# A change to a kernel

A Trainium2 kernel in raw Bass. Each change is traced through the code before it is run; then its result is given, and at the end why.

## The inputs

From the reference program:

~~~python
kernel_name = 'mk_flamingo_gated_d1_seqx_r4_e1a205'
~~~

The reference program's inputs, by name, type and shape:

~~~text
x: float32 [128, 128, 256]
ctx_1024: float32 [128, 128, 256]
g_xattn: float32 [1]
g_ffn: float32 [1]
L0_xattn_wq: float32 [256, 256]
L0_xattn_wk: float32 [256, 256]
L0_xattn_wv: float32 [256, 256]
L0_xattn_wo_w: float32 [256, 256]
L0_xattn_wo_b: float32 [256]
L0_ffn_w_router: float32 [256, 16]
L0_ffn_w_fc: float32 [16, 256, 128]
L0_ffn_w_gate: float32 [16, 256, 128]
L0_ffn_w_proj: float32 [16, 128, 256]
~~~

## The kernel

This version passes the check below. Parts that the changes do not touch are left out, as marked.

~~~python
from contextlib import ExitStack
import numpy as np
import concourse.bass as bass
from concourse import mybir
F32 = mybir.dt.float32
F32R = mybir.dt.float32r
BF16 = mybir.dt.bfloat16
ALU = mybir.AluOpType
ACT = mybir.ActivationFunctionType
AX_X = mybir.AxisListType.X
P = 128
SEQS, SEQ, DIM = 128, 128, 256
# ... lines 13 to 15 left out
KC = DIM // P
# ... lines 17 to 27 left out
QB = SEQ // 32
def wait_for(eng, sem, value):
    if isinstance(value, int) and value <= 0:
        return
    eng.wait_ge(sem, value)
class Pair:
# ... lines 34 to 43 left out
    def par(self):
# ... lines 45 to 54 left out
    def landed(self):
        return (self.half + 1) * 16
def attention_block(nc, ctx, T, D):
    def sb(name, shape, dt=F32):
        return ctx.enter_context(nc.sbuf_tensor(name, shape, dt))
    def pb(name):
        return ctx.enter_context(nc.psum_tensor(name, [P, 512], F32))
    def sem(name):
        return ctx.enter_context(nc.semaphore(name))
    x_in_sb = sb("x_in_sb", [P, 2, 2, DIM])
# ... lines 65 to 71 stand in the diff
    tb = sb("tb", [P, DIM])
    cos = sb("cos_sb", [P, SEQ])
    sin = sb("sin_sb", [P, SEQ])
# ... lines 75 to 81 stand in the diff
    ones = sb("ones_r", [P, P], F32R)
    stats = sb("stats", [P, 2, 6])
    stats2 = sb("stats2", [P, 2, 6])
    mv = sb("mv", [P, 2, 2])
    mv2 = sb("mv2", [P, 2, 2])
# ... lines 87 to 93 stand in the diff
    xt_lo = sb("xt_lo", [P, KC, 2, SEQ], F32R)
    ct_hi = sb("ct_hi", [P, KC, 2, SEQ], F32R)
    ct_lo = sb("ct_lo", [P, KC, 2, SEQ], F32R)
    q_cos = sb("q_cos", [P, KC, 2 * SEQ])
    q_sin = sb("q_sin", [P, KC, 2 * SEQ])
# ... lines 99 to 104 stand in the diff
    q_hi = sb("q_hi", [P, 2, KC, 2, 2, SEQ], F32R)
# ... lines 106 to 114 stand in the diff
    rden = sb("rden", [P, 2, HEADS])
    att = sb("att", [P, 2, DIM])
    at_hi = sb("at_hi", [P, KC, 2, SEQ], F32R)
    at_lo = sb("at_lo", [P, KC, 2, SEQ], F32R)
    x1 = sb("x1", [P, 2, 2, DIM])
    xn2 = sb("xn2", [P, 2, 2, DIM])
    x2t = sb("x2t", [P, KC, 2, SEQ])
    lt_sb = sb("lt_sb", [64, SEQ])
    gates = T["gates"]
    logits = T["logits"]
    ST = [pb(f"ST{i}") for i in range(4)]
# ... lines 126 to 139 stand in the diff
    xr_in = [sem("xr_in0"), sem("xr_in1")]
    x1_out = [sem("x1_out0"), sem("x1_out1")]
    xn2_out = [sem("xn2_out0"), sem("xn2_out1")]
# ... lines 143 to 149 stand in the diff
            step(Pair(i, 1))
        for c in range(PAIRS - 4, PAIRS + 2):
            step(Pair(0, c))
    block = ctx.enter_context(nc.Block())
    @block.sync
    def _(sp):
# ... lines 156 to 162 stand in the diff
        sp.dma_start(gates[:, 0:1], D["g_xattn"].partition_broadcast(P)).then_inc(M["consts_in"], 16)
        sp.dma_start(gates[:, 1:2], D["g_ffn"].partition_broadcast(P)).then_inc(M["consts_in"], 16)
        half = EXPERTS * 2 * HID
        flat = T["w_in"][:]
        expert_weights = [(flat[:, k * half:(k + 1) * half].rearrange("p (e f n) -> p e f n", e=EXPERTS, f=2)[:, :, f],
                           D[name][:, k * P:(k + 1) * P].rearrange("e c n -> c e n"))
                          for k in range(KC) for f, name in enumerate(("w_gate", "w_fc"))]
# ... lines 170 to 176 stand in the diff
                    .then_inc(x_in[n.par], 16)
            n = s + 3
            if n.real:
                wait_for(sp, M["ct_lo_done"], (n - 1).n)
                sp.dma_start(c_in_sb[:, n.par:n.par + 1].rearrange("p o k b t -> p o (k b t)"),
                             D["ctx_t"][bass.ds(n.n, 1)].rearrange("o p f -> p o f")).then_inc(c_in[n.par], 16)
            n = s
            if n.real:
                wait_for(sp, M["xb_done"], (n - 1).n)
                sp.dma_start(xr_sb[:, n.par], D["x"][bass.ds(n.n * 2, 2)].rearrange("b t c -> t b c")) \
                    .then_inc(xr_in[n.par], 16)
            if s.beyond == -4:
                sp.dma_start(T["rev"][:], D["rev"]).then_inc(T["tables_in"], 16)
# ... lines 190 to 195 stand in the diff
                sp.wait_ge(M["x1_done"], (n + 1).n)
                sp.dma_start(D["x1_d"][:, bass.ds(n.n * 2, 2)], x1[:, n.par]).then_inc(x1_out[n.par], 16)
                sp.wait_ge(M["xn2_done"], (n + 1).n)
                sp.dma_start(D["xn2_d"][:, bass.ds(n.n * 2, 2)], xn2[:, n.par]).then_inc(xn2_out[n.par], 16)
        run(sp, step)
        for q in x1_out + xn2_out:
            sp.wait_ge(q, 16 * (PAIRS // 2))
    @block.gpsimd
    def _(pool):
# ... lines 205 to 208 left out
        def residual(n):
            pool.wait_ge(xr_in[n.par], n.landed())
            wait_for(pool, M["x1_done"], n.n)
            for b in range(2):
                last = pool.tensor_tensor(xb[:, b], xr_sb[:, n.par, b], tb[:], ALU.add)
            last.then_inc(M["xb_done"], 1)
        def scale_of_norm(n):
# ... lines 216 to 229 stand in the diff
                               c_in_sb[:, n.par].rearrange("p k b t -> p (k b t)"),
                               ct_hi[:].rearrange("p k b t -> p (k b t)").bitcast(F32), ALU.subtract) \
                .then_inc(M["ct_lo_done"], 1)
# ... lines 233 to 239 stand in the diff
        def key_rest(n):
            pool.wait_ge(M["k_hi_done"], (n + 1).n)
            wait_for(pool, M["scores_done"], (n - 1).n * 8)
            pool.wait_ge(M["k_rotated"], (n + 1).n)
            pool.tensor_tensor(k_lo[:, n.par].rearrange("p k b t -> p (k b t)"),
# ... lines 245 to 275 stand in the diff
            wait_for(act, M["pv_done"], (seq(n, b) - 2) * 4 + i + 1)
            act.activation(probs_t[:, b, i].rearrange("p j q -> p (j q)"), ST[i][:], ACT.Exp) \
                .then_inc(M["probs_done"], 1)
        def copy_out_t(n, b):
            act.wait_ge(M["pv_done"], seq(n, b) * 4 + 4)
            wait_for(act, M["o2_done"], seq(n, b) - 1)
            act.activation(out_t[:, b].rearrange("p i q -> p (i q)"), PO[:], ACT.Copy).then_inc(M["ot_copied"], 1)
        def input_head(n):
            wait_for(act, M["qt_done"], n.n)
            act.wait_ge(M["tx_done"], (n + 1).n)
            act.activation(xt_hi[:].rearrange("p k b t -> p (k b t)"), F0[:], ACT.Copy).then_inc(M["xt_hi_done"], 1)
        def context_head(n):
            wait_for(act, M["v_done"], n.n)
            act.wait_ge(c_in[n.par], n.landed())
            act.activation(ct_hi[:].rearrange("p k b t -> p (k b t)"),
                           c_in_sb[:, n.par].rearrange("p k b t -> p (k b t)"), ACT.Copy).then_inc(M["ct_hi_done"], 1)
# ... lines 292 to 295 left out
        def copy_logits_t(n):
            act.wait_ge(M["rt_done"], (n + 1).n)
            wait_for(act, M["lg_done"], n.n)
            act.activation(lt_sb[:], F2[0:64, 0:SEQ], ACT.Copy).then_inc(M["lt_copied"], 1)
        def copy_values(n):
            act.wait_ge(M["v_done"], (n + 1).n)
            act.wait_ge(M["setup_pool"], 2)
            wait_for(act, M["pv_done"], (n - 1).n * 8)
            act.activation(v_aug[:, n.par, :, :, 0:DK].rearrange("p b h d -> p (b h) d"),
                           F0[:].rearrange("p (h d) -> p h d", d=DK), ACT.Copy).then_inc(M["v_ready"], 1)
        def attention_head(n):
            act.wait_ge(M["at_done"], (n + 1).n)
            wait_for(act, M["wo_done"], n.n)
            act.activation(at_hi[:].rearrange("p k b t -> p (k b t)"), F2[:], ACT.Copy).then_inc(M["at_hi_done"], 1)
        def key_head(n):
            wait_for(act, M["scores_done"], (n - 1).n * 8)
# ... lines 312 to 352 stand in the diff
                act.activation(early, early, ACT.Exp).then_inc(M["soft_exp"], 1)
        run(act, step)
    @block.vector
# ... lines 356 to 368 stand in the diff
            for i in range(4):
# ... lines 370 to 389 stand in the diff
            dve.wait_ge(M["o2_done"], n.n * 2 + b + 1)
            wait_for(dve, M["at_done"], n.n)
            o2 = F2[:].rearrange("p (h d) -> p h d", d=32)
            dve.reciprocal(rden[:, b], o2[:, :, DK]).then_inc(M["rden_done"], 1)
            dve.wait_ge(M["rden_done"], n.n * 2 + b + 1)
            dve.tensor_tensor(att[:, b].rearrange("p (h d) -> p h d", d=DK), o2[:, :, 0:DK],
                              rden[:, b].rearrange("p (h o) -> p h o", o=1).broadcast_to([P, HEADS, DK]), ALU.mult) \
                .then_inc(M["att_done"], 1)
        def input_rest(n):
            dve.wait_ge(M["xt_hi_done"], (n + 1).n)
            dve.tensor_tensor(xt_lo[:].rearrange("p k b t -> p (k b t)"), F0[:],
                              xt_hi[:].rearrange("p k b t -> p (k b t)").bitcast(F32), ALU.subtract) \
                .then_inc(M["xt_lo_done"], 1)
        def scale(n, a):
            F, qc, qs = {"q": (F0, q_cos, q_sin), "k": (F1, k_cos, k_sin)}[a]
            dve.wait_ge(M[a + "t_done"], (n + 1).n)
            wait_for(dve, M[a + "_rotated"], n.n)
            for dst, table in ((qc, cos), (qs, sin)):
                last = dve.tensor_tensor(
                    dst[:].rearrange("p k (b t) -> p (k b) t", b=2),
                    F[:].rearrange("p (a t) -> p a t", t=SEQ),
                    table[:].rearrange("p (o t) -> p o t", o=1).broadcast_to([P, 4, SEQ]), ALU.mult)
            last.then_inc(M[a + "_scaled"], 1)
        def norm_stats(n):
            dve.wait_ge(x_in[n.par], n.landed())
            for b in range(2):
# ... lines 416 to 438 stand in the diff
                              at_hi[:].rearrange("p k b t -> p (k b t)").bitcast(F32), ALU.subtract) \
                .then_inc(M["at_lo_done"], 1)
        def residual(n):
            dve.wait_ge(M["wo_done"], (n + 1).n)
            dve.wait_ge(M["xb_done"], (n + 1).n)
            wait_for(dve, x1_out[n.par], (n - 2).landed())
            dve.scalar_tensor_tensor(out=x1[:, n.par].rearrange("p b c -> p (b c)"), in0=F1[:],
                                     scalar=gates[:, 2:3], in1=xb[:].rearrange("p b c -> p (b c)"),
                                     op0=ALU.mult, op1=ALU.add).then_inc(M["x1_done"], 1)
        def residual_stats(n):
            dve.wait_ge(M["x1_done"], (n + 1).n)
            for b in range(2):
# ... lines 451 to 470 stand in the diff
                            F2[:, 256:320].rearrange("p (b e) -> p b e", e=32)[:, :, 0:EXPERTS]) \
                .then_inc(M["logits_done"], 1)
        def early_softmax(part):
            row, early, early_logits = T["row"][:, :, 0:EARLY], T["scaled"][:, 0:EARLY], logits[:, 0:EARLY]
            def per_seq(a):
                return a.rearrange("p (b o) -> p b o", o=1).broadcast_to([P, EARLY, EXPERTS])
            if part == 0:
                dve.wait_ge(M["logits_done"], EARLY // 2)
                dve.tensor_reduce(row[:, 0], early_logits, AX_X, ALU.max).then_inc(M["soft_step"], 1)
            if part == 1:
                dve.wait_ge(M["soft_step"], 1)
                dve.tensor_tensor(early, early_logits, per_seq(row[:, 0]), ALU.subtract).then_inc(M["soft_step"], 1)
            if part == 2:
                dve.wait_ge(M["soft_exp"], 1)
                dve.tensor_reduce(row[:, 1], early, AX_X, ALU.add).then_inc(M["soft_step"], 1)
                dve.wait_ge(M["soft_step"], 3)
                dve.reciprocal(row[:, 2], row[:, 1]).then_inc(M["soft_step"], 1)
            if part == 3:
# ... lines 489 to 525 stand in the diff
                early_softmax(3)
# ... lines 527 to 535 stand in the diff
            pe.matmul(out, ll, rh, start=False, stop=False)
            return pe.matmul(out, lh, rl, start=False, stop=last)
        def scores(n, b):
            if b == 0:
                for done in ("q_hi_done", "q_lo_done", "k_hi_done", "k_lo_done"):
# ... lines 541 to 564 stand in the diff
            for i in range(4):
                rows = slice(32 * i, 32 * i + 32)
                pe.matmul(ST[i][:], ones[rows], shift[rows].rearrange("p c l -> p (c l)"), start=False, stop=True,
                          skip_group_check=True).then_inc(M["shifted"], 1)
        def values_unit(n, b, i):
            if b == 0 and i == 0:
                pe.wait_ge(M["v_ready"], (n + 1).n)
            pe.wait_ge(M["probs_done"], seq(n, b) * 4 + i + 1)
            if i == 0:
                wait_for(pe, M["ot_copied"], seq(n, b))
            for j in range(4):
                head = 8 * (j // 2) + 2 * i + j % 2
                last = pe.matmul(PO[32 * j:32 * j + 32, i * SEQ:(i + 1) * SEQ], v_aug[:, n.par, b, head],
                                 probs_t[:, b, i, j], start=True, stop=True)
            last.then_inc(M["pv_done"], 1)
        def untranspose(n, b):
            pe.wait_ge(M["ot_copied"], n.n * 2 + b + 1)
            if b == 0:
                wait_for(pe, M["logits_done"], (n - 1).n)
                wait_for(pe, M["at_lo_done"], n.n)
            else:
                pe.wait_ge(M["att_done"], n.n * 2 + 1)
            for i in range(4):
                last = pe.transpose(F2[:, i * SEQ:(i + 1) * SEQ], out_t[:, b, i], ident[:])
            last.then_inc(M["o2_done"], 1)
        def transposes(F, src):
            for k in range(KC):
                for b in range(2):
# ... lines 593 to 611 stand in the diff
            wait_for(pe, M["v_ready"], n.n)
            transposes(F0, xn).then_inc(M["tx_done"], 1)
        def normed2_t(n):
            pe.wait_ge(M["xn2_done"], (n + 1).n)
            pe.wait_ge(M["at_lo_done"], (n + 2).n if (n + 1).real else PAIRS)
            transposes(F2, xn2[:, n.par]).then_inc(M["x2t_done"], 1)
        def router(n):
            pe.wait_ge(M["x2t_copied"], (n + 1).n)
            for kk in range(KC):
                for b in range(2):
                    last = pe.matmul(F2[32 * b:32 * b + 32, 0:SEQ], wr[:, kk], x2t[:, kk, b],
                                     start=(kk == 0), stop=(kk == KC - 1))
            last.then_inc(M["rt_done"], 1)
        def logits_t(n):
# ... lines 626 to 695 stand in the diff
        return ctx.enter_context(nc.sbuf_tensor(name, shape, dt))
    def sem(name):
        return ctx.enter_context(nc.semaphore(name))
# ... lines 699 to 712 left out
    before = sb("before_b", [P, P], BF16)
# ... lines 714 to 717 left out
    CH = T["chunks"]
    w_hi, w_lo, w_in = [T[w][:].rearrange("p (c n) -> p c n", c=CH) for w in ("we_hi", "we_lo", "w_in")]
# ... lines 720 to 760 left out
    def _(dve):
# ... lines 762 to 793 left out
        for k in range(TOPK):
            dve.wait_ge(ranks_done, k + 1)
            for c in range(BANKS):
                last = dve.tensor_tensor(equal[:, c * NB:(c + 1) * NB],
# ... lines 798 to 808 left out
class Unit:
# ... lines 810 to 823 left out
    def landed(self):
        return (self.i + 1) * 16
def expert_block(nc, ctx, T, D):
    LOAD, PICK, DISPATCH, SPLIT, GATE, HIDDEN, OUTPUT, FETCH, MIX, COLLECT = -14, -12, -10, -2, 0, 2, 4, 12, 14, 16
    def sb(name, shape, dt=F32):
        return ctx.enter_context(nc.sbuf_tensor(name, shape, dt))
    def sem(name):
        return ctx.enter_context(nc.semaphore(name))
    def pb(name):
        return ctx.enter_context(nc.psum_tensor(name, [P, 512], F32))
    x_in_sb = T["scaled"][:].rearrange("p b e -> p (b e)")[:, 0:4 * DIM].rearrange("p (n c) -> p n c", c=DIM)
# ... lines 835 to 857 left out
    ident, iota = T["ident2"], T["iota"]
# ... lines 859 to 865 left out
    M = {n: sem(n) for n in names}
# ... lines 867 to 1048 left out
    def _(pe):
        def split_matmul(out, lhs, rhs, first=True, last=True):
            (lh, ll), (rh, rl) = lhs, rhs
            pe.matmul(out, lh, rh, start=first, stop=False)
            pe.matmul(out, ll, rh, start=False, stop=False)
            return pe.matmul(out, lh, rl, start=False, stop=last)
# ... lines 1055 to 1111 left out
def flamingo_kernel(nc, D):
    with ExitStack() as outer:
        def sb(name, shape, dt=F32):
            return outer.enter_context(nc.sbuf_tensor(name, shape, dt))
# ... lines 1116 to 1118 left out
        T = {"gates": sb("gates", [P, 4]), "logits": sb("logits", [P, SEQS, EXPERTS])}
# ... lines 1120 to 1124 left out
        T["tables_in"] = outer.enter_context(nc.semaphore("tables_in"))
        T["w_landed"] = outer.enter_context(nc.semaphore("w_landed"))
        T["iota"], T["ident2"] = sb("iota_sb", [P, SLOTS]), sb("ident2", [P, P])
        with ExitStack() as ctx:
            T["w_in"] = ctx.enter_context(nc.sbuf_tensor("w_in", [P, size], F32))
# ... lines 1130 to 1138 left out
def kernel(**inputs):
# ... lines 1140 to 1148 left out
    at = np.arange(P)
    arrays = {
        "x": a["x"], "ctx_t": ctx_t, "g_xattn": a["g_xattn"], "g_ffn": a["g_ffn"],
        "wq": np.ascontiguousarray(a["L0_xattn_wq"].T), "wk": np.ascontiguousarray(a["L0_xattn_wk"].T),
        "wv": np.ascontiguousarray(a["L0_xattn_wv"].T), "wo": wo, "wo_b": a["L0_xattn_wo_b"],
        "w_router": a["L0_ffn_w_router"], "w_fc": a["L0_ffn_w_fc"], "w_gate": a["L0_ffn_w_gate"],
        "w_proj": a["L0_ffn_w_proj"],
# ... lines 1156 to 1163 stand in the diff
        "iota_c": np.broadcast_to(np.arange(SLOTS, dtype=np.float32), (P, SLOTS)).copy(),
    }
    nc = bacc.Bacc("TRN2", target_bir_lowering=False, num_devices=1)
    D = {n: nc.dram_tensor(n, v.shape, F32, kind="ExternalInput").ap() for n, v in arrays.items()}
    D["out"] = nc.dram_tensor("out", [SEQS, SEQ, DIM], F32, kind="ExternalOutput").ap()
# ... lines 1169 to 1171 left out
~~~

## The check

Each version is built for the chip and then run in the instruction-level simulator with its race detector on. The run must end, and the outputs must be finite and agree with the reference within bounds. A version can fail by a data race, a semaphore race, a deadlock, NaN or inf, wrong values, a read of memory that it has not written, or a refusal by the build. The simulator fills memory that was never written with NaN and refuses most reads of bytes that still belong to an earlier tile.

## Change 1, to the kernel above

~~~diff
--- before.py
+++ after.py
@@ -65,7 +65,7 @@
     c_in_sb = sb("c_in_sb", [P, 2, KC, 2, SEQ])
     xr_sb = sb("xr_sb", [P, 2, 2, DIM])
     xb = sb("xb", [P, 2, DIM])
-    stage = sb("stage", [P, 4, KC, DIM])
+    stage = T["w_in"][:, 0:4 * KC * DIM].rearrange("p (a k e) -> p a k e", a=4, k=KC)
     w_hi = sb("w_hi", [P, 4, KC, DIM], F32R)
     w_lo = sb("w_lo", [P, 4, KC, DIM], F32R)
     wr = sb("wr", [P, KC, 32])
@@ -75,7 +75,6 @@
     band_f = sb("band_f", [P, SEQ])
     band = sb("band_sb", [P, 4, SEQ], BF16)
     qmask = sb("qmask_sb", [P, 2])
-    lows = sb("lows_sb", [P, 1])
     own = sb("own_sb", [P, 4 * QB])
     ident = sb("ident_sb", [P, P])
     ident_b = sb("ident_b", [P, P], BF16)
@@ -87,7 +86,11 @@
     ve = sb("ve", [P, 2])
     ve2 = sb("ve2", [P, 2])
     rstd = sb("rstd", [P, 2])
+    off = sb("off", [P, 2])
+    nm = sb("nm", [P, 2])
     rstd2 = sb("rstd2", [P, 2])
+    off2 = sb("off2", [P, 2])
+    nm2 = sb("nm2", [P, 2])
     mhalf = sb("mhalf", [P, 2])
     xn = sb("xn", [P, 2, DIM])
     xt_hi = sb("xt_hi", [P, KC, 2, SEQ], F32R)
@@ -99,6 +102,8 @@
     k_cos = sb("k_cos", [P, KC, 2 * SEQ])
     k_sin = sb("k_sin", [P, KC, 2 * SEQ])
     q_rot = sb("q_rot", [P, KC, 2 * SEQ])
+    q_head = sb("q_head", [P, KC, 2 * SEQ], F32R)
+    q_rest = sb("q_rest", [P, KC, 2 * SEQ])
     k_rot = sb("k_rot", [P, KC, 2 * SEQ])
     k_hi = sb("k_hi", [P, 2, KC, 2, SEQ], F32R)
     k_lo = sb("k_lo", [P, 2, KC, 2, SEQ], F32R)
@@ -106,9 +111,6 @@
     q_lo = sb("q_lo", [P, 2, KC, 2, 2, SEQ], F32R)
     v_aug = sb("v_aug", [P, 2, 2, HEADS, 32])
     part_max = sb("part_max", [P, 4, 2, 4 * QB])
-    neg_max = sb("neg_max", [P, 32])
-    neg_head = sb("neg_head", [P, 32], F32R)
-    neg_part = sb("neg_part", [P, 32])
     shift = sb("shift", [P, 4 * QB, 32], F32R)
     probs_t = sb("probs_t", [P, 2, 4, 4, SEQ])
     out_t = sb("out_t", [P, 2, 4, SEQ])
@@ -126,14 +128,14 @@
     PO = pb("PO")
     F0, F1, F2 = pb("F0"), pb("F1"), pb("F2")
     names = ("consts_in wproj_in w_split gate_tanh setup_dve setup_pool tb_done "
-             "ln_stats ln_aggr rstd_done ve_done xn_done xb_done "
+             "ln_stats ln_aggr rstd_done off_done ve_done xn_done xb_done "
              "tx_done xt_hi_done xt_lo_done ct_hi_done ct_lo_done qt_done kt_done v_done "
-             "q_scaled k_scaled q_rotated k_rotated q_hi_done q_lo_done k_hi_done k_lo_done v_ready "
-             "scores_done part_done turned_done neg_done shift_step shift_done shifted probs_done "
+             "q_scaled k_scaled q_rotated k_rotated q_head_done q_rest_done q_hi_done q_lo_done k_hi_done k_lo_done v_ready "
+             "scores_done part_done turned_done neg_done shift_done shifted probs_done "
              "pv_done ot_copied o2_done rden_done att_done "
-             "at_done at_hi_done at_lo_done wo_done x1_done ln2_stats ln2_aggr ve2_done rstd2_done xn2_done "
+             "at_done at_hi_done at_lo_done wo_done x1_done ln2_stats ln2_aggr ve2_done rstd2_done off2_done xn2_done "
              "x2t_done x2t_copied rt_done lt_copied lg_done logits_done "
-             "dve_passed pe_passed pool_passed soft_step soft_exp").split()
+             "pe_passed soft_step soft_exp").split()
     M = {n: sem(n) for n in names}
     x_in = [sem("x_in0"), sem("x_in1")]
     c_in = [sem("c_in0"), sem("c_in1")]
@@ -143,7 +145,7 @@
     def seq(n, b):
         return n.n * 2 + b
     def run(eng, step):
-        for c in range(-3, 2):
+        for c in range(-4, 2):
             step(Pair(0, c))
         with eng.Fori(1, PAIRS // 2 - 2) as i:
             step(Pair(i, 0))
@@ -156,7 +158,7 @@
         for k, name in enumerate(("wq", "wk", "wv", "wo")):
             sp.dma_start(stage[:, k], D[name].rearrange("(k p) e -> p k e", p=P)).then_inc(M["wproj_in"], 16)
         for dst, name in ((cos, "cos"), (sin, "sin"), (band_f, "band"), (qmask, "qmask"), (ident, "ident"),
-                          (lows, "lows"), (own, "own")):
+                          (own, "own")):
             sp.dma_start(dst[:], D[name]).then_inc(M["consts_in"], 16)
         sp.dma_start(wr[:, :, 0:EXPERTS], D["w_router"].rearrange("(k p) e -> p k e", p=P)).then_inc(M["consts_in"], 16)
         sp.dma_start(tb[:], D["wo_b"].partition_broadcast(P)).then_inc(M["consts_in"], 16)
@@ -170,7 +172,7 @@
         expert_weights.append((flat[:, KC * half:].rearrange("p (e n) -> p e n", e=EXPERTS),
                                D["w_proj"].rearrange("e h c -> h e c")))
         def step(s):
-            n = s + 3
+            n = s + 4
             if n.real:
                 wait_for(sp, M["xn_done"], (n - 1).n)
                 sp.dma_start(x_in_sb[:, n.par], D["x"][bass.ds(n.n * 2, 2)].rearrange("b t c -> t b c")) \
@@ -190,6 +192,7 @@
                 sp.dma_start(T["before_f"][:], D["before"]).then_inc(T["tables_in"], 16)
             if isinstance(s.i, int) and 0 <= s.c - (PAIRS - 4) < len(expert_weights):
                 dst, src = expert_weights[s.c - (PAIRS - 4)]
+                sp.wait_ge(M["w_split"], 2)
                 sp.dma_start(dst, src).then_inc(T["w_landed"], 16)
             n = s - 2
             if n.real:
@@ -216,14 +219,8 @@
             pool.wait_ge(M["ve_done"], (n + 1).n)
             wait_for(pool, M["xn_done"], n.n)
             pool.tensor_tensor(rstd[:], ve[:], mhalf[:], ALU.pow).then_inc(M["rstd_done"], 1)
-        def normed(n):
             pool.wait_ge(M["rstd_done"], (n + 1).n)
-            wait_for(pool, M["tx_done"], n.n)
-            pool.sem_inc(M["pool_passed"], 1)
-            for b in range(2):
-                last = pool.tensor_scalar(xn[:, b], x_in_sb[:, n.par, b], mv[:, b, 0:1], rstd[:, b:b + 1],
-                                          ALU.subtract, ALU.mult)
-            last.then_inc(M["xn_done"], 1)
+            pool.tensor_tensor(off[:], nm[:], rstd[:], ALU.mult).then_inc(M["off_done"], 1)
         def context_rest(n):
             pool.wait_ge(M["ct_hi_done"], (n + 1).n)
             pool.tensor_tensor(ct_lo[:].rearrange("p k b t -> p (k b t)"),
@@ -233,7 +230,7 @@
         def rotate(n, a):
             qc, qs, rot = {"q": (q_cos, q_sin, q_rot), "k": (k_cos, k_sin, k_rot)}[a]
             pool.wait_ge(M[a + "_scaled"], (n + 1).n)
-            for done in (a + "_hi_done", a + "_lo_done"):
+            for done in (("q_head_done", "q_rest_done") if a == "q" else ("k_hi_done", "k_lo_done")):
                 wait_for(pool, M[done], n.n)
             pool.tensor_tensor(rot[:, 0], qc[:, 0], qs[:, 1], ALU.subtract)
             pool.tensor_tensor(rot[:, 1], qc[:, 1], qs[:, 0], ALU.add).then_inc(M[a + "_rotated"], 1)
@@ -245,31 +242,40 @@
                                k_rot[:].rearrange("p k t -> p (k t)"),
                                k_hi[:, n.par].rearrange("p k b t -> p (k b t)").bitcast(F32), ALU.subtract) \
                 .then_inc(M["k_lo_done"], 1)
+        def query_rest(n):
+            pool.wait_ge(M["q_head_done"], (n + 1).n)
+            wait_for(pool, M["q_lo_done"], n.n)
+            pool.wait_ge(M["q_rotated"], (n + 1).n)
+            pool.tensor_tensor(q_rest[:].rearrange("p k t -> p (k t)"), q_rot[:].rearrange("p k t -> p (k t)"),
+                               q_head[:].rearrange("p k t -> p (k t)").bitcast(F32), ALU.subtract) \
+                .then_inc(M["q_rest_done"], 1)
         def scale_of_norm2(n):
             pool.wait_ge(M["ve2_done"], (n + 1).n)
             wait_for(pool, M["xn2_done"], n.n)
             pool.tensor_tensor(rstd2[:], ve2[:], mhalf[:], ALU.pow).then_inc(M["rstd2_done"], 1)
+            pool.wait_ge(M["rstd2_done"], (n + 1).n)
+            pool.tensor_tensor(off2[:], nm2[:], rstd2[:], ALU.mult).then_inc(M["off2_done"], 1)
         def step(s):
+            if (s - 2).real:
+                scale_of_norm2(s - 2)
+            if (s + 2).real:
+                scale_of_norm(s + 2)
             if (s - 1).real:
                 residual(s - 1)
-            if (s + 2).real:
-                scale_of_norm(s + 2)
             if (s + 1).real:
                 rotate(s + 1, "k")
                 rotate(s + 1, "q")
+                query_rest(s + 1)
                 key_rest(s + 1)
             if (s + 2).real:
                 context_rest(s + 2)
-                normed(s + 2)
-            if (s - 1).real:
-                scale_of_norm2(s - 1)
         run(pool, step)
     @block.scalar
     def _(act):
-        act.wait_ge(M["consts_in"], 16 * 11)
+        act.wait_ge(M["consts_in"], 16 * 10)
         act.activation(gates[:, 2:4], gates[:, 0:2], ACT.Tanh).then_inc(M["gate_tanh"], 1)
         act.wait_ge(M["wproj_in"], 64)
-        act.activation(w_hi[:].rearrange("p a k e -> p (a k e)"), stage[:].rearrange("p a k e -> p (a k e)"), ACT.Copy) \
+        act.activation(w_hi[:].rearrange("p a k e -> p (a k e)"), stage.rearrange("p a k e -> p (a k e)"), ACT.Copy) \
             .then_inc(M["w_split"], 1)
         def exp_unit(n, b, i):
             act.wait_ge(M["shifted"], seq(n, b) * 4 + i + 1)
@@ -312,41 +318,70 @@
             act.wait_ge(M["k_rotated"], (n + 1).n)
             act.activation(k_hi[:, n.par].rearrange("p k b t -> p (k b t)"),
                            k_rot[:].rearrange("p k t -> p (k t)"), ACT.Copy).then_inc(M["k_hi_done"], 1)
-        def query_head(n):
+        def query_heads(n):
+            act.wait_ge(M["q_rotated"], (n + 1).n)
+            wait_for(act, M["q_rest_done"], n.n)
+            act.activation(q_head[:].rearrange("p k t -> p (k t)"), q_rot[:].rearrange("p k t -> p (k t)"), ACT.Copy) \
+                .then_inc(M["q_head_done"], 1)
             wait_for(act, M["scores_done"], (n - 1).n * 8)
-            act.wait_ge(M["q_rotated"], (n + 1).n)
+            act.wait_ge(M["q_head_done"], (n + 1).n)
             for e in range(2):
                 last = act.activation(q_hi[:, n.par, :, :, e].rearrange("p k b t -> p (k b) t"),
-                                      q_rot[:].rearrange("p k (b t) -> p (k b) t", b=2),
+                                      q_head[:].rearrange("p k (b t) -> p (k b) t", b=2).bitcast(F32),
                                       ACT.Copy, scale=qmask[:, e:e + 1])
             last.then_inc(M["q_hi_done"], 1)
+        def query_rests(n):
+            act.wait_ge(M["q_rest_done"], (n + 1).n)
+            for e in range(2):
+                last = act.activation(q_lo[:, n.par, :, :, e].rearrange("p k b t -> p (k b) t"),
+                                      q_rest[:].rearrange("p k (b t) -> p (k b) t", b=2),
+                                      ACT.Copy, scale=qmask[:, e:e + 1])
+            last.then_inc(M["q_lo_done"], 1)
+        def normed(n):
+            act.wait_ge(M["off_done"], (n + 1).n)
+            wait_for(act, M["tx_done"], n.n)
+            for b in range(2):
+                last = act.activation(xn[:, b], x_in_sb[:, n.par, b], ACT.Identity,
+                                      bias=off[:, b:b + 1], scale=rstd[:, b:b + 1])
+            last.then_inc(M["xn_done"], 1)
+        def normed2(n):
+            act.wait_ge(M["off2_done"], (n + 1).n)
+            wait_for(act, xn2_out[n.par], (n - 2).landed())
+            for b in range(2):
+                last = act.activation(xn2[:, n.par, b], x1[:, n.par, b], ACT.Identity,
+                                      bias=off2[:, b:b + 1], scale=rstd2[:, b:b + 1])
+            last.then_inc(M["xn2_done"], 1)
         def step(s):
-            if (s + 1).real:
-                input_head(s + 1)
             if (s - 1).real:
                 copy_out_t(s - 1, 1)
-            for i in range(4):
-                if s.real:
+            if (s + 2).real:
+                normed(s + 2)
+            if (s - 2).real:
+                normed2(s - 2)
+            if (s - 1).real:
+                attention_head(s - 1)
+            if s.real:
+                for i in range(4):
                     exp_unit(s, 0, i)
-                if i == 3 and (s - 1).real:
-                    attention_head(s - 1)
-            if (s + 1).real:
-                key_head(s + 1)
-            if (s + 1).real:
-                copy_values(s + 1)
-            if (s + 2).real:
-                context_head(s + 2)
-            if s.real:
                 copy_out_t(s, 0)
             if (s - 2).real:
                 copy_normed2_t(s - 2)
-            for i in range(4):
-                if s.real:
+            if (s + 1).real:
+                key_head(s + 1)
+                copy_values(s + 1)
+            if (s - 2).real:
+                copy_logits_t(s - 2)
+            if (s + 1).real:
+                query_heads(s + 1)
+            if (s + 2).real:
+                context_head(s + 2)
+            if (s + 1).real:
+                query_rests(s + 1)
+            if s.real:
+                for i in range(4):
                     exp_unit(s, 1, i)
-                if i == 1 and (s - 2).real:
-                    copy_logits_t(s - 2)
-            if (s + 1).real:
-                query_head(s + 1)
+            if (s + 2).real:
+                input_head(s + 2)
             if s.beyond == 0:
                 early = T["scaled"][:, 0:EARLY].rearrange("p b e -> p (b e)")
                 act.wait_ge(M["soft_step"], 2)
@@ -356,13 +391,14 @@
     def _(dve):
         dve.memset(wr[:, :, EXPERTS:32], 0.0).then_inc(M["setup_dve"], 1)
         dve.memset(ones[:].bitcast(F32), 1.0).then_inc(M["setup_dve"], 1)
+        dve.memset(part_max[:, :, 1], 0.0).then_inc(M["setup_dve"], 1)
         dve.wait_ge(M["gate_tanh"], 1)
         dve.tensor_scalar(tb[:], tb[:], gates[:, 2:3], None, ALU.mult).then_inc(M["tb_done"], 1)
         dve.tensor_copy(ident_b[:], ident[:]).then_inc(M["setup_dve"], 1)
         for j in range(4):
             dve.tensor_copy(band[:, j], band_f[:]).then_inc(M["setup_dve"], 1)
         dve.wait_ge(M["w_split"], 1)
-        dve.tensor_tensor(w_lo[:].rearrange("p a k e -> p (a k e)"), stage[:].rearrange("p a k e -> p (a k e)"),
+        dve.tensor_tensor(w_lo[:].rearrange("p a k e -> p (a k e)"), stage.rearrange("p a k e -> p (a k e)"),
                           w_hi[:].rearrange("p a k e -> p (a k e)").bitcast(F32), ALU.subtract).then_inc(M["w_split"], 1)
         def partial_max(n, b):
             wait_for(dve, M["turned_done"], seq(n, b))
@@ -370,20 +406,14 @@
                 dve.wait_ge(M["scores_done"], seq(n, b) * 4 + i + 1)
                 dve.tensor_reduce(part_max[:, i, 0], ST[i][:].rearrange("p (c l) -> p c l", l=32), AX_X, ALU.max,
                                   apply_transpose=True).then_inc(M["part_done"], 1)
-            dve.wait_ge(M["part_done"], seq(n, b) * 5 + 4)
-            dve.tensor_copy(part_max[:, :, 1], part_max[:, :, 0]).then_inc(M["part_done"], 1)
         def shift_of(n, b):
+            neg = PO[:, P:P + 32]
             dve.wait_ge(M["turned_done"], seq(n, b) + 1)
-            dve.tensor_reduce(neg_max[:], F1[:, 0:P].rearrange("p (j l) -> p l j", l=32), AX_X, ALU.max,
+            dve.tensor_reduce(neg, PO[:, 0:P].rearrange("p (j l) -> p l j", l=32), AX_X, ALU.max,
                               negate=True).then_inc(M["neg_done"], 1)
             dve.wait_ge(M["neg_done"], seq(n, b) + 1)
-            dve.tensor_copy(neg_head[:], neg_max[:]).then_inc(M["shift_step"], 1)
-            dve.wait_ge(M["shift_step"], seq(n, b) * 2 + 1)
-            dve.scalar_tensor_tensor(out=neg_part[:], in0=neg_head[:].bitcast(F32), scalar=lows[:, 0:1], in1=neg_max[:],
-                                     op0=ALU.mult, op1=ALU.add).then_inc(M["shift_step"], 1)
-            dve.wait_ge(M["shift_step"], seq(n, b) * 2 + 2)
             wait_for(dve, M["shifted"], seq(n, b) * 4)
-            dve.tensor_tensor(shift[:], neg_part[:].rearrange("p (o l) -> p o l", o=1).broadcast_to([P, 4 * QB, 32]),
+            dve.tensor_tensor(shift[:], neg.rearrange("p (o l) -> p o l", o=1).broadcast_to([P, 4 * QB, 32]),
                               own[:].rearrange("p (c o) -> p c o", o=1).broadcast_to([P, 4 * QB, 32]), ALU.mult) \
                 .then_inc(M["shift_done"], 1)
         def normalise(n, b):
@@ -416,23 +446,13 @@
                 last = dve.bn_stats(stats[:, b], x_in_sb[:, n.par, b])
             last.then_inc(M["ln_stats"], 1)
             dve.wait_ge(M["ln_stats"], (n + 1).n)
-            wait_for(dve, M["xn_done"], n.n)
-            dve.sem_inc(M["dve_passed"], 1)
             for b in range(2):
                 last = dve.bn_aggr(mv[:, b], stats[:, b])
             last.then_inc(M["ln_aggr"], 1)
             dve.wait_ge(M["ln_aggr"], (n + 1).n)
-            wait_for(dve, M["rstd_done"], n.n)
+            wait_for(dve, M["off_done"], n.n)
+            dve.tensor_scalar(nm[:], mv[:, :, 0], -1.0, None, ALU.mult)
             dve.tensor_scalar_add(ve[:], mv[:, :, 1], EPS).then_inc(M["ve_done"], 1)
-        def query_rest(n):
-            dve.wait_ge(M["q_hi_done"], (n + 1).n)
-            for e in range(2):
-                last = dve.scalar_tensor_tensor(
-                    out=q_lo[:, n.par, :, :, e].rearrange("p k b t -> p (k b) t"),
-                    in0=q_rot[:].rearrange("p k (b t) -> p (k b) t", b=2), scalar=qmask[:, e:e + 1],
-                    in1=q_hi[:, n.par, :, :, e].rearrange("p k b t -> p (k b) t").bitcast(F32),
-                    op0=ALU.mult, op1=ALU.subtract)
-            last.then_inc(M["q_lo_done"], 1)
         def attention_rest(n):
             dve.wait_ge(M["at_hi_done"], (n + 1).n)
             dve.tensor_tensor(at_lo[:].rearrange("p k b t -> p (k b t)"), F2[:],
@@ -451,20 +471,13 @@
                 last = dve.bn_stats(stats2[:, b], x1[:, n.par, b])
             last.then_inc(M["ln2_stats"], 1)
             dve.wait_ge(M["ln2_stats"], (n + 1).n)
-            dve.sem_inc(M["dve_passed"], 1)
             for b in range(2):
                 last = dve.bn_aggr(mv2[:, b], stats2[:, b])
             last.then_inc(M["ln2_aggr"], 1)
             dve.wait_ge(M["ln2_aggr"], (n + 1).n)
-            wait_for(dve, M["rstd2_done"], n.n)
+            wait_for(dve, M["off2_done"], n.n)
+            dve.tensor_scalar(nm2[:], mv2[:, :, 0], -1.0, None, ALU.mult)
             dve.tensor_scalar_add(ve2[:], mv2[:, :, 1], EPS).then_inc(M["ve2_done"], 1)
-        def normed2(n):
-            dve.wait_ge(M["rstd2_done"], (n + 1).n)
-            wait_for(dve, xn2_out[n.par], (n - 2).landed())
-            for b in range(2):
-                last = dve.tensor_scalar(xn2[:, n.par, b], x1[:, n.par, b], mv2[:, b, 0:1],
-                                         rstd2[:, b:b + 1], ALU.subtract, ALU.mult)
-            last.then_inc(M["xn2_done"], 1)
         def keep_logits(n):
             dve.wait_ge(M["lg_done"], (n + 1).n)
             dve.tensor_copy(logits[:, bass.ds(n.n * 2, 2), :],
@@ -489,37 +502,35 @@
                 dve.wait_ge(M["soft_step"], 4)
                 dve.tensor_tensor(early, early, per_seq(row[:, 2]), ALU.mult).then_inc(M["soft_step"], 1)
         def step(s):
-            if (s + 1).real:
-                input_rest(s + 1)
-            if (s - 2).real:
-                normed2(s - 2)
             if s.real:
                 partial_max(s, 0)
+            if (s - 1).real:
+                normalise(s - 1, 1)
+            if s.real:
                 shift_of(s, 0)
             if s.beyond == 0:
                 early_softmax(0)
                 early_softmax(1)
-            if (s - 1).real:
-                normalise(s - 1, 1)
             if (s + 1).real:
                 scale(s + 1, "k")
-                scale(s + 1, "q")
             if (s - 1).real:
                 attention_rest(s - 1)
-            if (s + 2).real:
-                norm_stats(s + 2)
+            if (s + 1).real:
+                scale(s + 1, "q")
             if s.real:
                 partial_max(s, 1)
+            if (s + 3).real:
+                norm_stats(s + 3)
+            if s.real:
                 shift_of(s, 1)
+                normalise(s, 0)
+            if (s - 2).real:
+                keep_logits(s - 2)
             if (s - 1).real:
                 residual(s - 1)
                 residual_stats(s - 1)
-            if (s - 2).real:
-                keep_logits(s - 2)
-            if (s + 1).real:
-                query_rest(s + 1)
-            if s.real:
-                normalise(s, 0)
+            if (s + 2).real:
+                input_rest(s + 2)
             if s.beyond == 0:
                 early_softmax(2)
             if s.beyond == 1:
@@ -527,9 +538,9 @@
         run(dve, step)
     @block.tensor
     def _(pe):
-        pe.wait_ge(M["consts_in"], 16 * 11)
+        pe.wait_ge(M["consts_in"], 16 * 10)
         pe.wait_ge(M["w_split"], 2)
-        pe.wait_ge(M["setup_dve"], 7)
+        pe.wait_ge(M["setup_dve"], 8)
         def split_matmul(out, lhs, rhs, first=True, last=True):
             (lh, ll), (rh, rl) = lhs, rhs
             pe.matmul(out, lh, rh, start=first, stop=False)
@@ -541,24 +552,22 @@
                     pe.wait_ge(M[done], (n + 1).n)
             for i in range(4):
                 wait_for(pe, M["probs_done"], (seq(n, b) - 1) * 4 + i + 1)
-                pe.matmul(ST[i][:], ident_b[:], band[:].rearrange("p j q -> p (j q)"), start=True, stop=False,
-                          skip_group_check=True)
             for m in range(KC):
-                for k_part, q_part in ((k_hi, q_hi), (k_lo, q_hi), (k_hi, q_lo)):
+                for t, (k_part, q_part) in enumerate(((k_hi, q_hi), (k_lo, q_hi), (k_hi, q_lo))):
                     for i in range(4):
                         rows = slice(32 * i, 32 * i + 32)
-                        last = pe.matmul(ST[i][:, m * 2 * SEQ:(m + 1) * 2 * SEQ], k_part[rows, n.par, m, b],
-                                         q_part[rows, n.par, m, b].rearrange("p e t -> p (e t)"),
-                                         start=False, stop=False, skip_group_check=True)
-                        if m == KC - 1 and q_part is q_lo:
-                            last.then_inc(M["scores_done"], 1)
+                        pe.matmul(ST[i][:, m * 2 * SEQ:(m + 1) * 2 * SEQ], k_part[rows, n.par, m, b],
+                                  q_part[rows, n.par, m, b].rearrange("p e t -> p (e t)"),
+                                  start=(t == 0), stop=False, skip_group_check=True)
+            for i in range(4):
+                for near, far in ((slice(0, 64), slice(64, 128)), (slice(64, 128), slice(0, 64))):
+                    last = pe.matmul(ST[i][near].rearrange("p (j q) -> p j q", q=SEQ)[:, :, far], ident_b[near, near],
+                                     band[near, :, far], start=False, stop=False, skip_group_check=True)
+                last.then_inc(M["scores_done"], 1)
         def turn_max(n, b):
-            pe.wait_ge(M["part_done"], seq(n, b) * 5 + 5)
-            if b == 0:
-                wait_for(pe, M["x1_done"], (n - 1).n)
-            elif (n + 1).real:
-                pe.wait_ge(M["k_scaled"], (n + 2).n)
-            pe.transpose(F1[:, 0:P], part_max[:].rearrange("p i d c -> p (i d c)"), ident[:]) \
+            pe.wait_ge(M["part_done"], seq(n, b) * 4 + 4)
+            wait_for(pe, M["ot_copied"], seq(n, b))
+            pe.transpose(PO[:, 0:P], part_max[:].rearrange("p i d c -> p (i d c)"), ident[:]) \
                 .then_inc(M["turned_done"], 1)
         def subtract_max(n, b):
             pe.wait_ge(M["shift_done"], seq(n, b) + 1)
@@ -593,19 +602,17 @@
                     last = pe.transpose(F[:, (2 * k + b) * SEQ:(2 * k + b + 1) * SEQ], src[:, b, k * P:(k + 1) * P],
                                         ident[:])
             return last
-        def project(F, w, hi, lo):
-            for m in range(KC):
-                for k in range(KC):
-                    last = split_matmul(F[:, m * 2 * SEQ:(m + 1) * 2 * SEQ],
-                                        [t[:, w, k, m * P:(m + 1) * P] for t in (w_hi, w_lo)],
-                                        [t[:, k].rearrange("p b t -> p (b t)") for t in (hi, lo)],
-                                        k == 0, k == KC - 1)
+        def project(F, w, hi, lo, m):
+            for k in range(KC):
+                last = split_matmul(F[:, m * 2 * SEQ:(m + 1) * 2 * SEQ],
+                                    [t[:, w, k, m * P:(m + 1) * P] for t in (w_hi, w_lo)],
+                                    [t[:, k].rearrange("p b t -> p (b t)") for t in (hi, lo)],
+                                    k == 0, k == KC - 1)
             return last
-        def apply(F, w, hi, lo):
-            for b in range(2):
-                for k in range(KC):
-                    last = split_matmul(F[:, b * DIM:(b + 1) * DIM], [t[:, k, b] for t in (hi, lo)],
-                                        [t[:, w, k] for t in (w_hi, w_lo)], k == 0, k == KC - 1)
+        def apply(F, w, hi, lo, b):
+            for k in range(KC):
+                last = split_matmul(F[:, b * DIM:(b + 1) * DIM], [t[:, k, b] for t in (hi, lo)],
+                                    [t[:, w, k] for t in (w_hi, w_lo)], k == 0, k == KC - 1)
             return last
         def inputs_t(n):
             pe.wait_ge(M["xn_done"], (n + 1).n)
@@ -626,70 +633,82 @@
             pe.wait_ge(M["lt_copied"], (n + 1).n)
             pe.sem_inc(M["pe_passed"], 1)
             pe.transpose(F2[:, 256:320], lt_sb[:], ident[0:64, 0:64]).then_inc(M["lg_done"], 1)
-        def query_projection(n):
-            pe.wait_ge(M["xt_hi_done"], (n + 1).n)
-            pe.wait_ge(M["xt_lo_done"], (n + 1).n)
-            project(F0, 0, xt_hi, xt_lo).then_inc(M["qt_done"], 1)
+        def query_projection(n, m):
+            if m == 0:
+                pe.wait_ge(M["xt_hi_done"], (n + 1).n)
+                pe.wait_ge(M["xt_lo_done"], (n + 1).n)
+            last = project(F0, 0, xt_hi, xt_lo, m)
+            if m == KC - 1:
+                last.then_inc(M["qt_done"], 1)
         def key_projection(n):
             pe.wait_ge(M["ct_hi_done"], (n + 1).n)
             pe.wait_ge(M["ct_lo_done"], (n + 1).n)
-            wait_for(pe, M["neg_done"], (n - 1).n * 2 + 1)
-            project(F1, 1, ct_hi, ct_lo).then_inc(M["kt_done"], 1)
+            wait_for(pe, M["x1_done"], (n - 2).n)
+            for m in range(KC):
+                last = project(F1, 1, ct_hi, ct_lo, m)
+            last.then_inc(M["kt_done"], 1)
         def value_projection(n):
             pe.wait_ge(M["q_scaled"], (n + 1).n)
-            apply(F0, 2, ct_hi, ct_lo).then_inc(M["v_done"], 1)
+            for b in range(2):
+                last = apply(F0, 2, ct_hi, ct_lo, b)
+            last.then_inc(M["v_done"], 1)
         def attention_t(n):
             pe.wait_ge(M["att_done"], n.n * 2 + 2)
             transposes(F2, att).then_inc(M["at_done"], 1)
-        def output_projection(n):
-            pe.wait_ge(M["at_hi_done"], (n + 1).n)
-            pe.wait_ge(M["at_lo_done"], (n + 1).n)
-            wait_for(pe, M["x1_done"], n.n)
-            if (n + 1).real:
-                pe.wait_ge(M["neg_done"], (n + 1).n * 2 + 2)
-            apply(F1, 3, at_hi, at_lo).then_inc(M["wo_done"], 1)
+        def output_projection(n, b):
+            if b == 0:
+                pe.wait_ge(M["at_hi_done"], (n + 1).n)
+                pe.wait_ge(M["at_lo_done"], (n + 1).n)
+                wait_for(pe, M["x1_done"], n.n)
+                if (n + 2).real:
+                    pe.wait_ge(M["k_scaled"], (n + 3).n)
+            last = apply(F1, 3, at_hi, at_lo, b)
+            if b == 1:
+                last.then_inc(M["wo_done"], 1)
         def step(s):
-            if (s + 1).real:
-                inputs_t(s + 1)
             if s.real:
                 scores(s, 0)
             if (s - 1).real:
                 untranspose(s - 1, 1)
+            if (s + 1).real:
+                key_projection(s + 1)
+                query_projection(s + 1, 0)
             if s.real:
                 turn_max(s, 0)
             if (s + 1).real:
-                key_projection(s + 1)
-                query_projection(s + 1)
+                query_projection(s + 1, 1)
+            if (s - 1).real:
+                attention_t(s - 1)
             if s.real:
                 subtract_max(s, 0)
                 values_unit(s, 0, 0)
-            if (s - 1).real:
-                attention_t(s - 1)
-            if s.real:
-                for i in range(1, 4):
-                    values_unit(s, 0, i)
+                values_unit(s, 0, 1)
+            if (s - 2).real:
+                normed2_t(s - 2)
+            if s.real:
+                values_unit(s, 0, 2)
+                values_unit(s, 0, 3)
                 scores(s, 1)
             if (s + 1).real:
                 value_projection(s + 1)
+            if (s - 2).real:
+                router(s - 2)
+            if (s - 1).real:
+                output_projection(s - 1, 0)
             if s.real:
                 turn_max(s, 1)
             if (s - 1).real:
-                output_projection(s - 1)
-            if (s - 2).real:
-                normed2_t(s - 2)
-            if s.real:
-                subtract_max(s, 1)
-                values_unit(s, 1, 0)
-            if (s - 2).real:
-                router(s - 2)
-            if s.real:
-                values_unit(s, 1, 1)
-                values_unit(s, 1, 2)
+                output_projection(s - 1, 1)
             if (s - 2).real:
                 logits_t(s - 2)
             if s.real:
-                values_unit(s, 1, 3)
                 untranspose(s, 0)
+                subtract_max(s, 1)
+            if (s + 2).real:
+                inputs_t(s + 2)
+            if s.real:
+                for i in range(4):
+                    values_unit(s, 1, i)
         run(pe, step)
 def routing_block(nc, ctx, T, D):
     def sb(name, shape, dt=F32):
@@ -1156,8 +1175,7 @@
         "cos": np.cos(angle).astype(np.float32), "sin": np.sin(angle).astype(np.float32),
         "band": np.where(np.abs(at[:, None] - at[None, :]) <= WINDOW, 0.0, -FAR).astype(np.float32),
         "qmask": np.stack([np.where(at // DK % 2 == e, float(DK) ** 0.5, 0.0) for e in range(2)], 1).astype(np.float32),
-        "lows": np.where(at // 16 % 2 == 1, -1.0, 0.0).astype(np.float32)[:, None].copy(),
-        "own": (at[:, None] % 16 == np.arange(4 * QB)[None, :]).astype(np.float32),
+        "own": (at[:, None] % 32 == np.arange(4 * QB)[None, :]).astype(np.float32),
         "ident": np.eye(P, dtype=np.float32),
         "rev": np.broadcast_to(EXPERTS - np.arange(EXPERTS, dtype=np.float32), (P, EXPERTS)).copy(),
         "before": (at[:, None] < at[None, :]).astype(np.float32),
~~~

### Trace

1. Hunks in the diff's order.
 - `stage` becomes a view of `T["w_in"]`, floats 0 to 2047 per partition; `lows` is removed.
 - `off`, `nm`, `off2`, `nm2` are added, as are `q_head` and `q_rest`; `neg_max`, `neg_head` and `neg_part` go.
 - Semaphores: `off_done`, `off2_done`, `q_head_done`, `q_rest_done` in; `shift_step`, `dve_passed`, `pool_passed` out.
 - `run` starts at -4; SP loads x at `s + 4`; expert weight DMAs wait for `w_split` 2; consts count 11 to 10.
 - Pool: `off` and `off2` products, `query_rest`, new step order; `normed` leaves.
 - ACT: `query_heads`, `query_rests`, `normed`, `normed2`, new step order.
 - DVE: zero half of `part_max`, `shift_of` through `PO[:, 128:160]`, `nm`/`nm2`, new step order.
 - PE: `scores` flags and band matmuls, `turn_max` into `PO`, projections split by `m` or `b`, F1 waits, new step order.
 - Host: `own` uses `% 32`.

2. `stage` in `w_in`. The projection DMAs write it, ACT reads it for `w_hi` (`w_split` 1), DVE reads it for `w_lo` (`w_split` 2). Could expert weights overwrite it early? `sp.wait_ge(M["w_split"], 2)` precedes each such DMA. The size of `w_in` is in a left-out line, but the view needs 8 KiB per partition, less than the `stage` tensor it replaces.

3. Counts. The old constants were seven tables plus `wr`, `tb` and two gates, 11; now six plus four, 10. `setup_dve` on DVE was 2 + 1 + 4 = 7; the `part_max` memset makes 8, and PE waits for 8. Both agree.

4. First norm. SP step -4 loads x(0), DVE step -3 runs `norm_stats(0)`, Pool and ACT step -2 run `scale_of_norm(0)` and `normed(0)`. `nm` has no increment of its own; `ve` follows it on DVE, whose queue the Trainium skill's PSUM page calls strict FIFO, and `ve_done` rides on `ve`. `mv` is now read by DVE alone. Overwriting `nm` and `ve` waits for `off_done` n; overwriting `rstd` and `off` waits for `xn_done` n. The x load of n waits for `xn_done` n-1, so its slot's reader n-2 is finished. This closes.

5. Second norm. ACT now reads `x1[:, n.par]`; does `residual(n)` overwrite `x1` before `normed2(n-2)` has read it? `x1_out` alone does not order that. At DVE step n+1, however, `keep_logits(n-1)` precedes `residual(n)`, and it waits for `lg_done` n, which needs xn2(n-1) and so xn2(n-2). Closed.

6. Max path through PO. `turn_max` waits for `ot_copied` seq(n,b), so the former contents are copied out. DVE reads PO 0:128, writes 128:160, waits for `neg_done`, reads it, and increments `shift_done`. PE writes PO again only in `values_unit`, after `probs_done`, which follows `shifted`, which follows `shift_done`. `shift_of` has one PSUM input per instruction and fp32 output there, both legal for VectorE. With `part_max[:, :, 1]` zero, each group of 32 turned rows has 16 real ones, which `% 32` selects. Closed.

7. F1. `key_projection(s+1)` waits for `x1_done` s-1, the reader of the output of s-2. `output_projection(s-1)` waits for `k_scaled` s+2, the scaling of s+1, projected earlier in the same PE step. Closed. F0: `inputs_t(s+2)` waits for `v_ready` s+2, and the next `query_projection` waits for both `xt_hi_done` and `xt_lo_done`. Closed.

8. `scores` flags. For m = 0 and m = 1 the t = 0 matmul has `start=(t == 0)`, both into the bank of `ST[i]`. The Trainium skill (PSUM page) says that such a matmul clears the written-bits of the whole 2 KiB bank in its quadrants. After m = 1, t = 0, columns 0 to 255 have clear bits. The band matmul with `start=False` then reaches columns in j = 0 and 1, and by that rule overwrites the score there instead of adding. The shift matmul likewise overwrites the untouched near columns of j = 0, 1. This is a wrong-value fault, visible only in compared results at the end. Nothing stops the run here.

9. F2 and the new DVE order. PE `untranspose(n, 0)` has, unchanged:
 `wait_for(pe, M["logits_done"], (n - 1).n)`.
 `logits_done` is incremented once per pair, by `keep_logits` on DVE, so keep_logits(k) brings it to k+1. In step s, `untranspose(s, 0)` therefore needs `keep_logits(s-2)`.
 DVE `normalise(s, 0)` has `dve.wait_ge(M["o2_done"], n.n * 2 + b + 1)`, and `o2_done` comes from `untranspose`.
 The new DVE step reads: `shift_of(s, 1)`, `normalise(s, 0)`, then `keep_logits(s - 2)`. The old step had `keep_logits(s - 2)` ahead of `normalise(s, 0)`. Does the new order close a cycle?

10. By hand.
 - s = 0: `untranspose(0,0)` has value -1, no wait; o2_done becomes 1; `normalise(0,0)` needs 1 and passes. No `keep_logits`.
 - s = 1: `untranspose(0,1)` makes 2. `untranspose(1,0)` has value 0, no wait, and makes 3. `normalise(1,0)` needs 3 and passes. No `keep_logits`, since s-2 = -1.
 - s = 2, first loop trip with i = 1, half 0: `untranspose(1,1)` makes 4. `logits_t(0)` raises `lg_done` to 1. `untranspose(2,0)` waits for `logits_done` >= 1, which is 0. DVE stands at `normalise(2,0)`, waiting for `o2_done` >= 5, which is 4. `keep_logits(0)`, the only source of `logits_done` 1, is behind that wait on the same queue.
 PE waits for DVE and DVE for PE, whatever the timing. Middle trip s = 30: `untranspose(30,0)` needs 29, from `keep_logits(28)`, behind `normalise(30,0)`; the same shape, but never reached.

11. Could an earlier stop pre-empt it? PE step s before that point: `normed2_t(s-2)` needs xn2 from ACT `normed2`, issued before the exps, and `at_lo_done` s from `attention_rest(s-1)`, ahead of `partial_max(s,1)`. `value_projection` needs `q_scaled`, which DVE issues before `partial_max(s,1)`. ACT `copy_logits_t(s-2)` follows `copy_values(s+1)`, and PE's router follows its value projection. `query_heads` needs `scores_done` 8s, from the previous pair. These advance, so steps 0 and 1 complete and step 2 reaches the cycle.

12. Weighing. The cycle of step 10 is certain on every schedule and met in pair 2. The overwritten scores of step 8 would be judged only when outputs are compared, which never happens. No illegal operand or unordered access was found among the printed lines. The forecast is a deadlock between PE at `untranspose(2, 0)` and DVE at `normalise(2, 0)`.

Verdict before the run: it deadlocks (chance of passing: 3 in 100).

### Result

The version deadlocked.

~~~text
DeadlockException: Deadlock detected!
simulate(): machine quiescent with 5 timeline(s) still parked — deadlock:
  Core 0: PE waits for DVE, DVE waits for PE.
  The program has branches, so an instruction said to be still to come may never run.
  Core 0: PE is stuck at I-2632 (EventSemaphore, just before kernel.py:597): logits_done (Sem163) is 0 and must be >= 1. DVE I-1491 (TensorCopy, kernel.py:483) would add 1, but comes 4 instructions after I-1486, where DVE is stuck; 7 more instructions would add to it.
  Core 0: DVE is stuck at I-1486 (EventSemaphore, just before kernel.py:423): o2_done (Sem144) is 4 and must be >= 5. PE I-2465 (Matmult, kernel.py:597) adds 1 on each pass of its loop, and PE is stuck in that loop at I-2632; 12 more instructions would add to it.
  Core 0: ACT is stuck at I-8980 (FusedRegOps, just before kernel.py:283): shifted (Sem140) is 20 and must be >= 21. PE I-2512 (Matmult, kernel.py:576) adds 1 on each pass of its loop, and PE is stuck in that loop at I-2632; 47 more instructions would add to it.
  Core 0: SP is stuck at I-8968 (FusedRegOps, just before kernel.py:178): xn_done (Sem114) is 5 and must be >= 6. ACT I-686 (Activation, kernel.py:344) adds 1 on each pass of its loop, and ACT is stuck in that loop at I-8980; 3 more instructions would add to it.
  Core 0: PL is stuck at I-362 (EventSemaphore, just before kernel.py:255): ve2_done (Sem154) is 1 and must be >= 2. DVE I-1519 (TensorScalarPtr, kernel.py:480) would add 1, but comes 14 instructions after I-1486, where DVE is stuck; 6 more instructions would add to it.
~~~

## Trying a fix

Step 10 found this: PE at `untranspose(2, 0)` has `logits_done` 0 of 1, DVE at `normalise(2, 0)` has `o2_done` 4 of 5. `keep_logits` must precede `normalise` again. Step 8's second bank-clearing start also needs mending: only the first matmul may clear.

~~~diff
--- before.py
+++ after.py
@@ -524,7 +524,8 @@
             if s.real:
                 shift_of(s, 1)
-                normalise(s, 0)
             if (s - 2).real:
                 keep_logits(s - 2)
+            if s.real:
+                normalise(s, 0)
             if (s - 1).real:
                 residual(s - 1)
@@ -559,5 +560,5 @@
                         pe.matmul(ST[i][:, m * 2 * SEQ:(m + 1) * 2 * SEQ], k_part[rows, n.par, m, b],
                                   q_part[rows, n.par, m, b].rearrange("p e t -> p (e t)"),
-                                  start=(t == 0), stop=False, skip_group_check=True)
+                                  start=(m == 0 and t == 0), stop=False, skip_group_check=True)
             for i in range(4):
                 for near, far in ((slice(0, 64), slice(64, 128)), (slice(64, 128), slice(0, 64))):
~~~

`logits_t(s - 2)` precedes `untranspose(s, 0)` on PE, so `keep_logits(s - 2)` can finish before `normalise(s, 0)` waits. In each `ST[i]` one start clears the bank; m = 1 then finds clear bits and overwrites, and the band and shift matmuls add. No count or space total moves. The main risk is a race or a wrong value in the reordered norm or query path that the deadlock hid; the printed waits appear to cover those. Chance of passing: 79 in 100.

The patched version passed the check.

The run confirms that the two hunks together pass; the patched version was not run on a chip. Putting `keep_logits(s - 2)` ahead of `normalise(s, 0)` removes the cycle, so the patch cures the fault. The `start=(m == 0 and t == 0)` hunk was never tested alone and rests on the written-bit rule. DVE now waits for `lg_done` before `normalise(s, 0)`. No possible overlap is lost, since the `o2_done` count that `normalise(s, 0)` needs comes from `untranspose(s, 0)`, which itself waits for `keep_logits(s - 2)`. By the printed waits a place ahead of `shift_of(s, 1)` should also serve.

## Why change 1 failed

The rule that decides the case comes from the code and the message: one engine's waits block everything behind them on its queue. Both blamed waits also stand in the kernel before the change. There `keep_logits(s - 2)` came ahead of `normalise(s, 0)`, and that order protected them. A chip would hang too: the Trainium skill's page on hangs names unsatisfiable semaphore waits as a cause.

The trace in hindsight. Step 10 decided it: its hand count is what the message prints. Step 11's claim that steps 0 and 1 complete is borne out.

Step 2 is false in "less than the `stage` tensor it replaces": both are 4·2·256 floats, 8 KiB per partition. It also rested on the left-out size of `w_in`; the patched version keeps that view and passes.

Step 8's second fault was not run to a comparison. By the PSUM page its bit count holds, with columns 0 to 255 cleared by the m = 1 start. The patched version does not have it.

To carry over. When an in-order engine's per-step calls are reordered, take each increment that has a new wait ahead of it, whichever of the two moved, and check whether that wait can be met only after the increment, directly or through a chain of other engines. Start at the first trip where the threshold is positive.
